# Main-loop work redistributed: adjacency-to-mask conversion on ScalarE through a steep Sigmoid, tile finishing on VectorE, finishing buffers placed in w_fold

A Trainium2 kernel in raw Bass, reviewed for correctness before it was run.

## The reference

~~~python
import numpy as np
import jax
import jax.numpy as jnp
def _softmax(x, axis=-1):
    return jax.nn.softmax(x, axis=axis)
def _gelu(x):
    return jax.nn.gelu(x, approximate=True)
def _silu(x):
    return jax.nn.silu(x)
def _sigmoid(x):
    return jax.nn.sigmoid(x)
def _layernorm(x, axis=-1, eps=1e-05):
    m = jnp.mean(x, axis=axis, keepdims=True)
    v = jnp.var(x, axis=axis, keepdims=True)
    return (x - m) / jnp.sqrt(v + eps)
def _scatter_add(tgt, idx, src, axis=0):
    return tgt.at[idx].add(src)
def _segment_sum(src, seg, n):
    return jax.ops.segment_sum(src, seg, n)
kernel_name = 'mk_adj_preln_d1_adj_r2_3eb7bd'
def setup_inputs(seed: int=0):
    np.random.seed(seed)
    _w = jnp.asarray
    def _rec_inputs():
        import jax
        import jax.numpy as jnp
        _gk = jax.random.key(seed)
        x = -0.0002928 + 1 * jax.random.normal(jax.random.fold_in(_gk, 1), (4096, 256), jnp.float32)
        _w = (1.0 + jnp.arange(4096, dtype=jnp.float32)) ** (-0.5)
        _w = _w / _w.mean()
        _pij = jnp.clip(0.000976562 * _w[:, None] * _w[None, :], 0.0, 1.0)
        _a = jax.random.uniform(jax.random.fold_in(_gk, 2), (4096, 4096)) < _pij
        adj = _a.astype(jnp.int32)
        return (x, adj)
    x, adj = _rec_inputs()
    def _L0_gnn_setup():
        import jax, jax.numpy as jnp
        import numpy as np
        N, D_IN, D_OUT = (4096, 256, 256)
        key = jax.random.key(seed)
        ks = jax.random.split(key, 8)
        scale_in = 1.0 / np.sqrt(D_IN)
        scale_cat = 1.0 / np.sqrt(2 * D_OUT)
        return {'x': jax.random.normal(ks[0], (N, D_IN), dtype=jnp.float32), 'adj': jax.random.randint(ks[1], (N, N), 0, 2, dtype=jnp.int32), 'W_self': jax.random.uniform(ks[2], (D_IN, D_OUT), jnp.float32, -scale_in, scale_in), 'b_self': jax.random.uniform(ks[3], (D_OUT,), jnp.float32, -scale_in, scale_in), 'W_nb': jax.random.uniform(ks[4], (D_IN, D_OUT), jnp.float32, -scale_in, scale_in), 'b_nb': jax.random.uniform(ks[5], (D_OUT,), jnp.float32, -scale_in, scale_in), 'W_comb': jax.random.uniform(ks[6], (2 * D_OUT, D_OUT), jnp.float32, -scale_cat, scale_cat), 'b_comb': jax.random.uniform(ks[7], (D_OUT,), jnp.float32, -scale_cat, scale_cat)}
    _L0_gnn_all = _L0_gnn_setup()
    _L0_gnn_in = {k: v for k, v in _L0_gnn_all.items() if k in ('W_self', 'b_self', 'W_nb', 'b_nb', 'W_comb', 'b_comb')}
    del _L0_gnn_all
    return {'x': x, 'adj': adj, 'L0_gnn_W_self': _L0_gnn_in['W_self'], 'L0_gnn_b_self': _L0_gnn_in['b_self'], 'L0_gnn_W_nb': _L0_gnn_in['W_nb'], 'L0_gnn_b_nb': _L0_gnn_in['b_nb'], 'L0_gnn_W_comb': _L0_gnn_in['W_comb'], 'L0_gnn_b_comb': _L0_gnn_in['b_comb']}
def reference(x, adj, L0_gnn_W_self, L0_gnn_b_self, L0_gnn_W_nb, L0_gnn_b_nb, L0_gnn_W_comb, L0_gnn_b_comb):
    import jax
    import jax.numpy as jnp
    def _L0_gnn_ref(x, adj, W_self, b_self, W_nb, b_nb, W_comb, b_comb):
        import jax, jax.numpy as jnp
        import numpy as np
        N, D_IN, D_OUT = (4096, 256, 256)
        mask = (adj > 0).astype(x.dtype)
        deg = jnp.sum(mask, axis=1, keepdims=True)
        agg = mask @ x / jnp.maximum(deg, 1.0)
        self_f = x @ W_self + b_self
        nb_f = agg @ W_nb + b_nb
        combined = jnp.concatenate([self_f, nb_f], axis=-1)
        out = combined @ W_comb + b_comb
        return jax.nn.relu(out)
    h = jnp.maximum(_layernorm(x, axis=-1), 0.0)
    x = x + _L0_gnn_ref(h, adj, L0_gnn_W_self, L0_gnn_b_self, L0_gnn_W_nb, L0_gnn_b_nb, L0_gnn_W_comb, L0_gnn_b_comb)
    return x
_drawn_inputs = setup_inputs
def setup_inputs(seed=0):
    import zlib
    import numpy as np
    out = dict(_drawn_inputs(seed))
    spreads = {}
    factors = {'L0_gnn_b_self': 5.977, 'L0_gnn_b_nb': 5.284, 'L0_gnn_b_comb': 3.14}
    for name, (base, spread) in spreads.items():
        noise = np.random.default_rng([zlib.crc32(name.encode()), seed]).standard_normal(out[name].shape)
        drawn = base * np.exp(spread * noise) if base else spread * noise
        out[name] = jnp.asarray(drawn.astype(out[name].dtype))
    for name, factor in factors.items():
        out[name] = (out[name] * factor).astype(out[name].dtype)
    return out
~~~

## The kernel before

This version passed the check below.

~~~python
from contextlib import ExitStack
import concourse.bass as bass
from concourse import mybir
ALU = mybir.AluOpType
ACT = mybir.ActivationFunctionType
F32 = mybir.dt.float32
F16 = mybir.dt.float16
I32 = mybir.dt.int32
P = 128
EPS = 1e-5
LIMIT = 1024.0
MAGNITUDE = 0x7FFFFFFF
EXPONENT = 0x7F800000
INVERSE = 254 << 23
TINY = 1e-30
GROUP = 4
BODY = 8
LEVELS = 5
MASKS = 4
RAWS = 2 * MASKS
Z_BANKS = 4
WARM_UP = 10
def gnn_kernel(nc, x, adj_t, w_self_t, w_nb_t, w_comb, b_hidden, b_comb, out):
    N, D = x.shape
    T = N // P
    KC = D // P
    HALF = T * P // 2
    x_dram = x.rearrange("(p t) d -> p t d", p=P)
    out_dram = out.rearrange("(p t) d -> p t d", p=P)
    with ExitStack() as ctx:
        def sb(name, shape, dt):
            return ctx.enter_context(nc.sbuf_tensor(name, shape, dt))
        def psum(name, shape, dt):
            return ctx.enter_context(nc.psum_tensor(name, shape, dt))
        def sem(name):
            return ctx.enter_context(nc.semaphore(name))
        x_sb = sb("x_sb", [P, T, D], F32)
        s_sb = sb("s_sb", [P, T, D], F32)
        z = sb("z", [P, T, 2 * D], F16)
        raw = sb("raw", [P, RAWS, HALF], I32)
        mask = sb("mask", [P, MASKS, 2 * HALF], F16)
        mask_halves = mask[:, :, :].rearrange("p s (e n) -> p (s e) n", e=2)
        w_fold = sb("w_fold", [P, KC, 2 * D], F32)
        unscale = sb("unscale", [P, D], F32)
        bias = sb("bias", [P, D], F32)
        ident = sb("ident", [P, P], F32)
        ones = sb("ones", [P, P], F32)
        ones_column = sb("ones_column", [P, 1], F16)
        h_space = sb("h_space", [P, 4, D], F32)
        h = h_space[:, 0:2, :]
        h_t = h_space[:, 2:4, :].rearrange("p b (c n) -> p b c n", c=KC)
        block_sums = h_space[:, :, :].rearrange("p b n -> p (b n)").bitcast(F16)
        counts = sb("counts", [P, 2, P], F16)
        moments = sb("moments", [P, GROUP, 6], F32)
        mean_sum = sb("mean_sum", [P, GROUP], F32)
        mean_gap = sb("mean_gap", [P, GROUP], F32)
        square_sum = sb("square_sum", [P, GROUP], F32)
        within = sb("within", [P, GROUP], F32)
        between = sb("between", [P, GROUP], F32)
        var_eps = sb("var_eps", [P, GROUP], F32)
        std = sb("std", [P, GROUP], F32)
        r0 = sb("r0", [P, GROUP], F32)
        newton_a = sb("newton_a", [P, GROUP], F32)
        newton_b = sb("newton_b", [P, GROUP], F32)
        rstd = sb("rstd", [P, 2, GROUP], F32)
        shift = sb("shift", [P, 2, GROUP], F32)
        deg = sb("deg", [P, 1], F32)
        rdeg = sb("rdeg", [P, 1], F32)
        low_sum = sb("low_sum", [P, D], F32)
        whole_sum = sb("whole_sum", [P, D], F32)
        pre = sb("pre", [P, D], F32)
        b_cols = sb("b_cols", [P, 2 * KC], F32)
        w_stage = mask[:, MASKS - 1, :].bitcast(F32)
        ws_t = w_stage[:, 0:KC * D].rearrange("p (c n) -> p c n", c=KC)
        wn_t = w_stage[:, KC * D:2 * KC * D].rearrange("p (c n) -> p c n", c=KC)
        wc = w_stage[:, 2 * KC * D:4 * KC * D].rearrange("p (c n) -> p c n", c=2 * KC)
        stage2 = mask[:, MASKS - 2, :].bitcast(F32)
        abs_wn = stage2[:, 0:KC * D].rearrange("p (c n) -> p c n", c=KC)
        b_wide = stage2[:, KC * D:KC * D + 2 * KC * P].rearrange("p (c n) -> p c n", c=2 * KC)
        b_comb_bc = stage2[:, 5 * D:6 * D]
        share = stage2[:, 6 * D:7 * D]
        rescale = stage2[:, 7 * D:8 * D]
        acc = [psum(f"acc{i}", [P, 512], F32) for i in range(2)]
        ps_ht = [psum(f"ps_ht{i}", [P, 512], F32) for i in range(2)]
        ps_zs = [psum(f"ps_zs{i}", [P, 512], F32) for i in range(Z_BANKS)]
        ps_wn, ps_ws = ps_zs[0:KC], ps_zs[KC:2 * KC]
        ps_colsum, ps_bias = acc
        ps_deg = ps_ht
        x_landed = [sem(f"x_landed{i}") for i in range(2)]
        wn_landed = sem("wn_landed")
        ws_landed = sem("ws_landed")
        biases_landed = sem("biases_landed")
        early_landed = [sem(f"early_landed{i}") for i in range(2)]
        raw_landed = [sem(f"raw_landed{i}") for i in range(RAWS)]
        ident_zero = sem("ident_zero")
        ident_ready = sem("ident_ready")
        ones_ready = sem("ones_ready")
        b_wide_ready = sem("b_wide_ready")
        wn_folded = sem("wn_folded")
        ws_folded = sem("ws_folded")
        ws_ready = sem("ws_ready")
        abs_ready = sem("abs_ready")
        colsum_ready = sem("colsum_ready")
        share_ready = sem("share_ready")
        unscale_ready = sem("unscale_ready")
        rescale_ready = sem("rescale_ready")
        bias_summed = sem("bias_summed")
        bias_ready = sem("bias_ready")
        wn_ready = sem("wn_ready")
        moments_ready = sem("moments_ready")
        sums_ready = sem("sums_ready")
        parts_ready = sem("parts_ready")
        var_ready = sem("var_ready")
        std_ready = sem("std_ready")
        r0_ready = sem("r0_ready")
        newton_a_ready = sem("newton_a_ready")
        newton_b_ready = sem("newton_b_ready")
        rstd_ready = sem("rstd_ready")
        shift_ready = sem("shift_ready")
        h_ready = sem("h_ready")
        ht_in_psum = sem("ht_in_psum")
        ht_ready = sem("ht_ready")
        zs_in_psum = sem("zs_in_psum")
        zs_copied = sem("zs_copied")
        zs_taken = sem("zs_taken")
        bias_added = sem("bias_added")
        converted = sem("converted")
        tile_summed = sem("tile_summed")
        counts_step = [sem(f"counts_step{i}") for i in range(LEVELS)]
        deg_ready = sem("deg_ready")
        rdeg_ready = sem("rdeg_ready")
        low_sum_ready = sem("low_sum_ready")
        whole_sum_ready = sem("whole_sum_ready")
        scaled_ready = sem("scaled_ready")
        pre_ready = sem("pre_ready")
        relu_ready = sem("relu_ready")
        out_ready = sem("out_ready")
        stored = sem("stored")
        def row(tensor, t):
            if isinstance(t, int):
                return tensor[:, t, :]
            return tensor[:, bass.ds(t, 1), :].rearrange("p a n -> p (a n)")
        block = ctx.enter_context(nc.Block())
        @block.sync
        def _(sp):
            def load_x(group):
                tiles = slice(group * GROUP, (group + 1) * GROUP)
                sp.dma_start(x_sb[:, tiles, :], x_dram[:, tiles, :]).then_inc(x_landed[group % 2], 16)
            wc_dram = w_comb.rearrange("(c p) n -> p c n", p=P)
            sp.dma_start(wn_t, w_nb_t.rearrange("(c p) n -> p c n", p=P)).then_inc(wn_landed, 16)
            sp.dma_start(wc[:, KC:2 * KC, :], wc_dram[:, KC:2 * KC, :]).then_inc(wn_landed, 16)
            load_x(0)
            sp.dma_start(b_cols[:, :], b_hidden).then_inc(biases_landed, 16)
            sp.dma_start(b_comb_bc, b_comb.broadcast_to([P, D])).then_inc(biases_landed, 16)
            sp.dma_start(ws_t, w_self_t.rearrange("(c p) n -> p c n", p=P)).then_inc(ws_landed, 16)
            sp.dma_start(wc[:, 0:KC, :], wc_dram[:, 0:KC, :]).then_inc(ws_landed, 16)
            load_x(1)
            for group in range(2, T // GROUP):
                sp.wait_ge(x_landed[group % 2], 16 * (group // 2))
                load_x(group)
            for half in range(RAWS):
                if half >= 2:
                    sp.wait_ge(early_landed[half % 2], 16 * (half // 2))
                sp.dma_start(raw[:, half, :], adj_t[half]).then_inc(early_landed[half % 2], 16)
            with sp.Fori(1, T // MASKS) as turn:
                for slot in range(RAWS):
                    sp.wait_ge(converted, turn * RAWS + (slot + 1 - RAWS))
                    sp.dma_start(raw[:, slot, :],
                                 adj_t[bass.ds(turn * RAWS + slot, 1)].rearrange("a p n -> p (a n)")
                                 ).then_inc(raw_landed[slot], 16)
        @block.gpsimd
        def _(pool):
            nc.gpsimd.memset(ident[:], 0.0).then_inc(ident_zero, 1)
            pool.wait_ge(ident_zero, 1)
            nc.gpsimd.affine_select(out=ident[:], in_=ident[:], compare_op=ALU.not_equal, fill=1.0, base=0,
                                    pattern=[[-1, P]], channel_multiplier=1).then_inc(ident_ready, 1)
            pool.wait_ge(ones_ready, 1)
            pool.wait_ge(biases_landed, 2 * 16)
            for c in range(2 * KC):
                last = nc.gpsimd.tensor_scalar(b_wide[:, c, :], ones[:], b_cols[:, c:c + 1], None, ALU.mult)
            last.then_inc(b_wide_ready, 1)
            pool.wait_ge(bias_ready, 1)
            def add_bias(t):
                pool.wait_ge(zs_copied, t + 1)
                nc.gpsimd.tensor_tensor(row(s_sb, t), row(s_sb, t), bias[:], ALU.add).then_inc(bias_added, 1)
            with pool.Fori(0, T) as t:
                add_bias(t)
            pool.wait_ge(bias_added, T)
            with pool.Fori(0, T) as t:
                pool.wait_ge(scaled_ready, t + 1)
                nc.gpsimd.tensor_tensor(pre[:], pre[:], row(s_sb, t), ALU.add).then_inc(pre_ready, 1)
                pool.wait_ge(relu_ready, t + 1)
                nc.gpsimd.tensor_tensor(row(x_sb, t), row(x_sb, t), pre[:], ALU.add).then_inc(out_ready, 1)
        @block.scalar
        def _(act):
            def normalise(t, k):
                pair, q = k // GROUP, k % GROUP
                nc.scalar.activation(h[:, k % 2, :], row(x_sb, t), ACT.Relu, bias=shift[:, pair, q:q + 1],
                                     scale=rstd[:, pair, q:q + 1]).then_inc(h_ready, 1)
            def take_ht(t, b):
                act.wait_ge(ht_in_psum, t + 1)
                nc.scalar.copy(h_t[:, b].rearrange("p c n -> p (c n)"), ps_ht[b][:, 0:D]).then_inc(ht_ready, 1)
            def copy_zs(t, b):
                act.wait_ge(zs_in_psum, t + 1)
                nc.scalar.copy(row(z, t)[:, 0:D], ps_zs[b][:, 0:D])
                nc.scalar.copy(row(s_sb, t), ps_zs[b][:, D:2 * D]).then_inc(zs_copied, 1)
            def deviation(group):
                act.wait_ge(var_ready, group + 1)
                nc.scalar.activation(std[:], var_eps[:], ACT.Sqrt).then_inc(std_ready, 1)
            def step(t, k):
                first = T if not isinstance(t, int) else t
                if k % GROUP == 0:
                    act.wait_ge(shift_ready, t + GROUP)
                if first >= 2:
                    act.wait_ge(ht_in_psum, t - 1)
                normalise(t, k)
                if first >= 3:
                    act.wait_ge(zs_in_psum, t - 2)
                if first >= 1:
                    take_ht(t - 1, (k - 1) % 2)
                if first >= 2:
                    copy_zs(t - 2, (k - 2) % Z_BANKS)
            deviation(0)
            step(0, 0)
            act.wait_ge(ws_folded, 1)
            for c in range(KC):
                last = nc.scalar.copy(w_fold[:, c, D:2 * D], ps_ws[c][:, 0:D])
            last.then_inc(ws_ready, 1)
            step(1, 1)
            step(2, 2)
            deviation(1)
            for t in range(3, BODY - 1):
                step(t, t)
            with act.Fori(1, T // BODY) as turn:
                deviation(turn * 2)
                step(turn * BODY - 1, BODY - 1)
                for k in range(0, 3):
                    step(turn * BODY + k, k)
                deviation(turn * 2 + 1)
                for k in range(3, BODY - 1):
                    step(turn * BODY + k, k)
            step(T - 1, BODY - 1)
            act.wait_ge(zs_in_psum, T - 2)
            take_ht(T - 1, 1)
            copy_zs(T - 2, (T - 2) % Z_BANKS)
            copy_zs(T - 1, (T - 1) % Z_BANKS)
            def finish(t, b):
                act.wait_ge(tile_summed, t + 1)
                nc.scalar.copy(low_sum[:], acc[b][:, D:2 * D]).then_inc(low_sum_ready, 1)
                act.wait_ge(pre_ready, t + 1)
                nc.scalar.activation(pre[:], pre[:], ACT.Relu).then_inc(relu_ready, 1)
            with act.Fori(0, T // MASKS - 1) as turn:
                for k in range(MASKS):
                    finish(turn * MASKS + k, k % 2)
                act.wait_ge(out_ready, (turn + 1) * MASKS)
                act.dma_start(out_dram[:, bass.ds(turn * MASKS, MASKS), :],
                              x_sb[:, bass.ds(turn * MASKS, MASKS), :]).then_inc(stored, 16)
            for t in range(T - MASKS, T):
                finish(t, t % 2)
                act.wait_ge(out_ready, t + 1)
                act.dma_start(out_dram[:, t, :], x_sb[:, t, :]).then_inc(stored, 16)
            act.wait_ge(stored, 16 * (T // MASKS - 1 + MASKS))
        @block.vector
        def _(dve):
            def variance(group):
                for q in range(GROUP):
                    last = nc.vector.bn_stats(moments[:, q, :], row(x_sb, group * GROUP + q))
                last.then_inc(moments_ready, 1)
                dve.wait_ge(moments_ready, group + 1)
                nc.vector.tensor_tensor(mean_sum[:], moments[:, :, 1], moments[:, :, 4], ALU.add)
                nc.vector.tensor_tensor(mean_gap[:], moments[:, :, 1], moments[:, :, 4], ALU.subtract)
                nc.vector.tensor_tensor(square_sum[:], moments[:, :, 2], moments[:, :, 5],
                                        ALU.add).then_inc(sums_ready, 1)
                dve.wait_ge(sums_ready, group + 1)
                nc.vector.tensor_scalar(within[:], square_sum[:], 1.0 / D, EPS, ALU.mult, ALU.add)
                nc.vector.scalar_tensor_tensor(out=between[:], in0=mean_gap[:], scalar=0.25, in1=mean_gap[:],
                                               op0=ALU.mult, op1=ALU.mult).then_inc(parts_ready, 1)
                dve.wait_ge(parts_ready, group + 1)
                nc.vector.tensor_tensor(var_eps[:], within[:], between[:], ALU.add).then_inc(var_ready, 1)
            def normaliser(group, pair, peeled):
                dve.wait_ge(std_ready, group + 1)
                nc.vector.reciprocal(r0[:], std[:]).then_inc(r0_ready, 1)
                dve.wait_ge(r0_ready, group + 1)
                nc.vector.tensor_tensor(newton_a[:], var_eps[:], r0[:], ALU.mult).then_inc(newton_a_ready, 1)
                dve.wait_ge(newton_a_ready, group + 1)
                nc.vector.scalar_tensor_tensor(out=newton_b[:], in0=newton_a[:], scalar=-0.5, in1=r0[:],
                                               op0=ALU.mult, op1=ALU.mult).then_inc(newton_b_ready, 1)
                dve.wait_ge(newton_b_ready, group + 1)
                if not peeled:
                    dve.wait_ge(h_ready, (group - 1) * GROUP)
                nc.vector.scalar_tensor_tensor(out=rstd[:, pair, :], in0=newton_b[:], scalar=1.5, in1=r0[:],
                                               op0=ALU.add, op1=ALU.mult).then_inc(rstd_ready, 1)
                dve.wait_ge(rstd_ready, group + 1)
                nc.vector.scalar_tensor_tensor(out=shift[:, pair, :], in0=mean_sum[:], scalar=-0.5,
                                               in1=rstd[:, pair, :], op0=ALU.mult,
                                               op1=ALU.mult).then_inc(shift_ready, GROUP)
            def low_part(t, b):
                dve.wait_ge(zs_copied, t + 1)
                nc.vector.tensor_tensor(row(z, t)[:, D:2 * D], ps_zs[b][:, 0:D], row(z, t)[:, 0:D],
                                        ALU.subtract).then_inc(zs_taken, 1)
            def to_mask(half):
                nc.vector.tensor_scalar(row(mask_halves, half), row(raw, half), 0, None,
                                        ALU.is_gt).then_inc(converted, 1)
            nc.vector.memset(ones_column[:], 1.0)
            nc.vector.memset(ones[:], 1.0).then_inc(ones_ready, 1)
            dve.wait_ge(x_landed[0], 16)
            variance(0)
            dve.wait_ge(wn_folded, 1)
            for c in range(KC):
                last = nc.vector.tensor_scalar(abs_wn[:, c, :].bitcast(I32), ps_wn[c][:, 0:D].bitcast(I32),
                                               MAGNITUDE, None, ALU.bitwise_and)
            last.then_inc(abs_ready, 1)
            normaliser(0, 0, True)
            dve.wait_ge(colsum_ready, 1)
            nc.vector.tensor_scalar(share, ps_colsum[:, 0:D], TINY, 1.0 / LIMIT,
                                    ALU.max, ALU.mult).then_inc(share_ready, 1)
            dve.wait_ge(share_ready, 1)
            nc.vector.tensor_scalar(unscale[:].bitcast(I32), share.bitcast(I32), EXPONENT, None,
                                    ALU.bitwise_and).then_inc(unscale_ready, 1)
            dve.wait_ge(unscale_ready, 1)
            nc.vector.tensor_scalar(rescale.bitcast(I32), unscale[:].bitcast(I32), -1.0, float(INVERSE),
                                    ALU.mult, ALU.add).then_inc(rescale_ready, 1)
            dve.wait_ge(rescale_ready, 1)
            for c in range(KC):
                last = nc.vector.tensor_tensor(w_fold[:, c, 0:D], ps_wn[c][:, 0:D], rescale, ALU.mult)
            last.then_inc(wn_ready, 1)
            dve.wait_ge(bias_summed, 1)
            nc.vector.tensor_tensor(bias[:], ps_bias[:, 0:D], b_comb_bc, ALU.add).then_inc(bias_ready, 1)
            dve.wait_ge(x_landed[1], 16)
            variance(1)
            normaliser(1, 1, True)
            for t in range(0, GROUP - 1):
                low_part(t, t % Z_BANKS)
            dve.wait_ge(early_landed[0], 16)
            to_mask(0)
            with dve.Fori(1, T // BODY) as turn:
                dve.wait_ge(x_landed[0], turn * 16 + 16)
                variance(turn * 2)
                normaliser(turn * 2, 0, False)
                dve.wait_ge(early_landed[1], turn * 16)
                to_mask(turn * 2 - 1)
                for t in range(-GROUP - 1, -1):
                    low_part(turn * BODY + t, t % Z_BANKS)
                dve.wait_ge(x_landed[1], turn * 16 + 16)
                variance(turn * 2 + 1)
                normaliser(turn * 2 + 1, 1, False)
                dve.wait_ge(early_landed[0], turn * 16 + 16)
                to_mask(turn * 2)
                for t in range(-1, GROUP - 1):
                    low_part(turn * BODY + t, t % Z_BANKS)
            for t in range(T - GROUP - 1, T):
                low_part(t, t % Z_BANKS)
            dve.wait_ge(early_landed[1], 16 * RAWS // 2)
            to_mask(RAWS - 1)
            def count(t, k):
                for level in range(LEVELS):
                    width = HALF >> level
                    if level == 0:
                        left, right = mask[:, k, 0:HALF], mask[:, k, HALF:2 * HALF]
                    else:
                        dve.wait_ge(counts_step[level - 1], t + 1)
                        left, right = block_sums[:, 0:width], block_sums[:, width:2 * width]
                    target = block_sums[:, 0:width] if level < LEVELS - 1 else counts[:, k % 2, :]
                    nc.vector.tensor_tensor(target, left, right, ALU.add).then_inc(counts_step[level], 1)
            def finish(t, b):
                dve.wait_ge(tile_summed, t + 1)
                nc.vector.tensor_scalar(deg[:], ps_deg[b][:, 0:1], 1.0, None, ALU.max).then_inc(deg_ready, 1)
                dve.wait_ge(low_sum_ready, t + 1)
                nc.vector.tensor_tensor(whole_sum[:], acc[b][:, 0:D], low_sum[:], ALU.add).then_inc(whole_sum_ready, 1)
                dve.wait_ge(deg_ready, t + 1)
                nc.vector.reciprocal(rdeg[:], deg[:]).then_inc(rdeg_ready, 1)
                dve.wait_ge(rdeg_ready, t + 1)
                dve.wait_ge(whole_sum_ready, t + 1)
                if not isinstance(t, int) or t > 0:
                    dve.wait_ge(out_ready, t)
                nc.vector.scalar_tensor_tensor(out=pre[:], in0=whole_sum[:], scalar=rdeg[:], in1=unscale[:],
                                               op0=ALU.mult, op1=ALU.mult).then_inc(scaled_ready, 1)
            def replace(turn, k):
                for slot in (2 * k, 2 * k + 1):
                    dve.wait_ge(raw_landed[slot], turn * 16 + 16)
                    to_mask(slot)
            def main_turn(turn, last):
                for k in range(MASKS):
                    t = turn * MASKS + k
                    count(t, k)
                    finish(t, k % 2)
                    if not last:
                        replace(turn, k)
            main_turn(0, False)
            with dve.Fori(1, T // MASKS - 1) as turn:
                main_turn(turn, False)
            main_turn(T // MASKS - 1, True)
        @block.tensor
        def _(pe):
            pe.wait_ge(ones_ready, 1)
            for _ in range(WARM_UP):
                nc.tensor.matmul(ps_bias[:, 0:P], ones[:], ones[:], start=True, stop=True)
            def fold(w_t, offset, target, c):
                for m in range(KC):
                    last = nc.tensor.matmul(target[c][:, 0:D], w_t[:, m, c * P:(c + 1) * P], wc[:, offset + m, :],
                                            start=(m == 0), stop=(m == KC - 1))
                return last
            pe.wait_ge(wn_landed, 2 * 16)
            for c in range(KC):
                last = fold(wn_t, KC, ps_wn, c)
            last.then_inc(wn_folded, 1)
            pe.wait_ge(ws_landed, 2 * 16)
            fold(ws_t, 0, ps_ws, 0)
            pe.wait_ge(abs_ready, 1)
            for c in range(KC):
                last = nc.tensor.matmul(ps_colsum[:, 0:D], ones[:], abs_wn[:, c, :],
                                        start=(c == 0), stop=(c == KC - 1))
            last.then_inc(colsum_ready, 1)
            fold(ws_t, 0, ps_ws, 1).then_inc(ws_folded, 1)
            pe.wait_ge(b_wide_ready, 1)
            for c in range(2 * KC):
                last = nc.tensor.matmul(ps_bias[:, 0:D], b_wide[:, c, :], wc[:, c, :],
                                        start=(c == 0), stop=(c == 2 * KC - 1))
            last.then_inc(bias_summed, 1)
            pe.wait_ge(ident_ready, 1)
            def transpose_h(t, b):
                pe.wait_ge(h_ready, t + 1)
                for c in range(KC):
                    last = nc.tensor.transpose(ps_ht[b][:, c * P:(c + 1) * P], h[:, b, c * P:(c + 1) * P], ident[:])
                last.then_inc(ht_in_psum, 1)
            def products(t, b, bank):
                pe.wait_ge(ht_ready, t + 1)
                for c in range(KC):
                    last = nc.tensor.matmul(ps_zs[bank][:, :], h_t[:, b, c, :], w_fold[:, c, :],
                                            start=(c == 0), stop=(c == KC - 1))
                last.then_inc(zs_in_psum, 1)
            def project(turn):
                peeled = isinstance(turn, int)
                for k in range(BODY):
                    t = turn * BODY + k
                    if not peeled or k >= 2:
                        pe.wait_ge(ht_ready, t - 1)
                    transpose_h(t, k % 2)
                    if peeled and k == 1:
                        pe.wait_ge(wn_ready, 1)
                        pe.wait_ge(ws_ready, 1)
                    if not peeled or k > Z_BANKS:
                        pe.wait_ge(zs_taken, t - Z_BANKS)
                    if not peeled or k >= 1:
                        products(t - 1, (k - 1) % 2, (k - 1) % Z_BANKS)
            project(0)
            with pe.Fori(1, T // BODY) as turn:
                project(turn)
            pe.wait_ge(zs_taken, T - Z_BANKS)
            products(T - 1, 1, (T - 1) % Z_BANKS)
            def sum_tile(t, k):
                peeled = isinstance(t, int)
                b = k % 2
                if not peeled or k >= 2:
                    pe.wait_ge(scaled_ready, t - 1)
                for j in range(T):
                    if j % (T // 2) == 0:
                        pe.wait_ge(converted, t * 2 + (1 + j // (T // 2)))
                    if peeled and k == 0 and j >= T - GROUP - 1:
                        pe.wait_ge(zs_taken, j + 1)
                    last = nc.tensor.matmul(acc[b][:, :], mask[:, k, j * P:(j + 1) * P], z[:, j, :],
                                            start=(j == 0), stop=(j == T - 1))
                pe.wait_ge(counts_step[LEVELS - 1], t + 1)
                nc.tensor.matmul(ps_deg[b][:, 0:1], counts[:, b, :], ones_column[:],
                                 start=True, stop=True).then_inc(tile_summed, 1)
            for k in range(MASKS):
                sum_tile(k, k)
            with pe.Fori(1, T // MASKS) as turn:
                for k in range(MASKS):
                    sum_tile(turn * MASKS + k, k)
def kernel(x, adj, L0_gnn_W_self, L0_gnn_b_self, L0_gnn_W_nb, L0_gnn_b_nb, L0_gnn_W_comb, L0_gnn_b_comb):
    import numpy as np
    import concourse.bacc as bacc
    from concourse.bass_utils import run_bass_kernel_spmd
    x, adj = np.asarray(x), np.asarray(adj)
    N, D = x.shape
    T, KC = N // P, D // P
    adj_t = adj.reshape(P, T, P, 2, T // 2).transpose(1, 3, 2, 4, 0).reshape(2 * T, P, N // 2)
    columns = [np.asarray(b).reshape(KC, P).T for b in (L0_gnn_b_self, L0_gnn_b_nb)]
    arrays = {
        "x": x,
        "adj_t": adj_t,
        "w_self_t": np.asarray(L0_gnn_W_self).T,
        "w_nb_t": np.asarray(L0_gnn_W_nb).T,
        "w_comb": np.asarray(L0_gnn_W_comb),
        "b_hidden": np.concatenate(columns, axis=1),
        "b_comb": np.asarray(L0_gnn_b_comb).reshape(1, D),
    }
    arrays = {name: np.ascontiguousarray(a) for name, a in arrays.items()}
    nc = bacc.Bacc("TRN2", target_bir_lowering=False, num_devices=1)
    ins = [nc.dram_tensor(name, a.shape, mybir.dt.from_np(a.dtype), kind="ExternalInput").ap()
           for name, a in arrays.items()]
    out = nc.dram_tensor("out", (N, D), F32, kind="ExternalOutput").ap()
    gnn_kernel(nc, *ins, out)
    return run_bass_kernel_spmd(nc, [arrays], core_ids=[0]).results[0]["out"]
~~~

## The change

In the aggregation phase the change moves the int32-to-fp16 mask conversion from VectorE to ScalarE. It uses Sigmoid(64·adj − 32), which rounds to exactly 0 or 1 in fp16. VectorE takes over the rest of each tile's epilogue: adding the self term, the relu and the residual add, the last two fused into one `scalar_tensor_tensor`. This removes the VectorE–GpSimd–ScalarE round trips per tile. The finishing buffers reuse `w_fold`, which is dead after the projection, and VectorE's main loop becomes a single unpeeled loop.

~~~diff
--- before.py
+++ after.py
@@ -17,8 +17,9 @@
 BODY = 8
 LEVELS = 5
 MASKS = 4
 RAWS = 2 * MASKS
+STEEP = 32.0
 Z_BANKS = 4
 WARM_UP = 10
 def gnn_kernel(nc, x, adj_t, w_self_t, w_nb_t, w_comb, b_hidden, b_comb, out):
     N, D = x.shape
@@ -50,8 +51,10 @@
         h = h_space[:, 0:2, :]
         h_t = h_space[:, 2:4, :].rearrange("p b (c n) -> p b c n", c=KC)
         block_sums = h_space[:, :, :].rearrange("p b n -> p (b n)").bitcast(F16)
         counts = sb("counts", [P, 2, P], F16)
+        low_sum, whole_sum = w_fold[:, 0, 0:D], w_fold[:, 0, D:2 * D]
+        scaled, pre = w_fold[:, 1, 0:D], w_fold[:, 1, D:2 * D]
         moments = sb("moments", [P, GROUP, 6], F32)
         mean_sum = sb("mean_sum", [P, GROUP], F32)
         mean_gap = sb("mean_gap", [P, GROUP], F32)
         square_sum = sb("square_sum", [P, GROUP], F32)
@@ -65,11 +68,9 @@
         rstd = sb("rstd", [P, 2, GROUP], F32)
         shift = sb("shift", [P, 2, GROUP], F32)
         deg = sb("deg", [P, 1], F32)
         rdeg = sb("rdeg", [P, 1], F32)
-        low_sum = sb("low_sum", [P, D], F32)
-        whole_sum = sb("whole_sum", [P, D], F32)
-        pre = sb("pre", [P, D], F32)
+        steep_bias = sb("steep_bias", [P, 1], F32)
         b_cols = sb("b_cols", [P, 2 * KC], F32)
         w_stage = mask[:, MASKS - 1, :].bitcast(F32)
         ws_t = w_stage[:, 0:KC * D].rearrange("p (c n) -> p c n", c=KC)
         wn_t = w_stage[:, KC * D:2 * KC * D].rearrange("p (c n) -> p c n", c=KC)
@@ -91,8 +92,9 @@
         ws_landed = sem("ws_landed")
         biases_landed = sem("biases_landed")
         early_landed = [sem(f"early_landed{i}") for i in range(2)]
         raw_landed = [sem(f"raw_landed{i}") for i in range(RAWS)]
+        steep_bias_ready = sem("steep_bias_ready")
         ident_zero = sem("ident_zero")
         ident_ready = sem("ident_ready")
         ones_ready = sem("ones_ready")
         b_wide_ready = sem("b_wide_ready")
@@ -132,9 +134,8 @@
         low_sum_ready = sem("low_sum_ready")
         whole_sum_ready = sem("whole_sum_ready")
         scaled_ready = sem("scaled_ready")
         pre_ready = sem("pre_ready")
-        relu_ready = sem("relu_ready")
         out_ready = sem("out_ready")
         stored = sem("stored")
         def row(tensor, t):
             if isinstance(t, int):
@@ -169,8 +170,9 @@
                                  adj_t[bass.ds(turn * RAWS + slot, 1)].rearrange("a p n -> p (a n)")
                                  ).then_inc(raw_landed[slot], 16)
         @block.gpsimd
         def _(pool):
+            nc.gpsimd.memset(steep_bias[:], -STEEP).then_inc(steep_bias_ready, 1)
             nc.gpsimd.memset(ident[:], 0.0).then_inc(ident_zero, 1)
             pool.wait_ge(ident_zero, 1)
             nc.gpsimd.affine_select(out=ident[:], in_=ident[:], compare_op=ALU.not_equal, fill=1.0, base=0,
                                     pattern=[[-1, P]], channel_multiplier=1).then_inc(ident_ready, 1)
@@ -184,14 +186,8 @@
                 pool.wait_ge(zs_copied, t + 1)
                 nc.gpsimd.tensor_tensor(row(s_sb, t), row(s_sb, t), bias[:], ALU.add).then_inc(bias_added, 1)
             with pool.Fori(0, T) as t:
                 add_bias(t)
-            pool.wait_ge(bias_added, T)
-            with pool.Fori(0, T) as t:
-                pool.wait_ge(scaled_ready, t + 1)
-                nc.gpsimd.tensor_tensor(pre[:], pre[:], row(s_sb, t), ALU.add).then_inc(pre_ready, 1)
-                pool.wait_ge(relu_ready, t + 1)
-                nc.gpsimd.tensor_tensor(row(x_sb, t), row(x_sb, t), pre[:], ALU.add).then_inc(out_ready, 1)
         @block.scalar
         def _(act):
             def normalise(t, k):
                 pair, q = k // GROUP, k % GROUP
@@ -243,21 +239,26 @@
             act.wait_ge(zs_in_psum, T - 2)
             take_ht(T - 1, 1)
             copy_zs(T - 2, (T - 2) % Z_BANKS)
             copy_zs(T - 1, (T - 1) % Z_BANKS)
-            def finish(t, b):
+            def take_low_sum(t, b):
                 act.wait_ge(tile_summed, t + 1)
-                nc.scalar.copy(low_sum[:], acc[b][:, D:2 * D]).then_inc(low_sum_ready, 1)
-                act.wait_ge(pre_ready, t + 1)
-                nc.scalar.activation(pre[:], pre[:], ACT.Relu).then_inc(relu_ready, 1)
+                nc.scalar.copy(low_sum, acc[b][:, D:2 * D]).then_inc(low_sum_ready, 1)
+            def to_mask(turn, k):
+                for slot in (2 * k, 2 * k + 1):
+                    act.wait_ge(raw_landed[slot], turn * 16 + 16)
+                    nc.scalar.activation(mask_halves[:, slot, :], raw[:, slot, :], ACT.Sigmoid, bias=steep_bias[:],
+                                         scale=2 * STEEP).then_inc(converted, 1)
+            act.wait_ge(steep_bias_ready, 1)
             with act.Fori(0, T // MASKS - 1) as turn:
                 for k in range(MASKS):
-                    finish(turn * MASKS + k, k % 2)
+                    take_low_sum(turn * MASKS + k, k % 2)
+                    to_mask(turn, k)
                 act.wait_ge(out_ready, (turn + 1) * MASKS)
                 act.dma_start(out_dram[:, bass.ds(turn * MASKS, MASKS), :],
                               x_sb[:, bass.ds(turn * MASKS, MASKS), :]).then_inc(stored, 16)
             for t in range(T - MASKS, T):
-                finish(t, t % 2)
+                take_low_sum(t, t % 2)
                 act.wait_ge(out_ready, t + 1)
                 act.dma_start(out_dram[:, t, :], x_sb[:, t, :]).then_inc(stored, 16)
             act.wait_ge(stored, 16 * (T // MASKS - 1 + MASKS))
         @block.vector
@@ -352,8 +353,9 @@
                 low_part(t, t % Z_BANKS)
             dve.wait_ge(early_landed[1], 16 * RAWS // 2)
             to_mask(RAWS - 1)
             def count(t, k):
+                dve.wait_ge(converted, t * 2 + 2)
                 for level in range(LEVELS):
                     width = HALF >> level
                     if level == 0:
                         left, right = mask[:, k, 0:HALF], mask[:, k, HALF:2 * HALF]
@@ -365,32 +367,24 @@
             def finish(t, b):
                 dve.wait_ge(tile_summed, t + 1)
                 nc.vector.tensor_scalar(deg[:], ps_deg[b][:, 0:1], 1.0, None, ALU.max).then_inc(deg_ready, 1)
                 dve.wait_ge(low_sum_ready, t + 1)
-                nc.vector.tensor_tensor(whole_sum[:], acc[b][:, 0:D], low_sum[:], ALU.add).then_inc(whole_sum_ready, 1)
+                nc.vector.tensor_tensor(whole_sum, acc[b][:, 0:D], low_sum, ALU.add).then_inc(whole_sum_ready, 1)
                 dve.wait_ge(deg_ready, t + 1)
                 nc.vector.reciprocal(rdeg[:], deg[:]).then_inc(rdeg_ready, 1)
                 dve.wait_ge(rdeg_ready, t + 1)
                 dve.wait_ge(whole_sum_ready, t + 1)
-                if not isinstance(t, int) or t > 0:
-                    dve.wait_ge(out_ready, t)
-                nc.vector.scalar_tensor_tensor(out=pre[:], in0=whole_sum[:], scalar=rdeg[:], in1=unscale[:],
+                nc.vector.scalar_tensor_tensor(out=scaled, in0=whole_sum, scalar=rdeg[:], in1=unscale[:],
                                                op0=ALU.mult, op1=ALU.mult).then_inc(scaled_ready, 1)
-            def replace(turn, k):
-                for slot in (2 * k, 2 * k + 1):
-                    dve.wait_ge(raw_landed[slot], turn * 16 + 16)
-                    to_mask(slot)
-            def main_turn(turn, last):
+                dve.wait_ge(scaled_ready, t + 1)
+                nc.vector.tensor_tensor(pre, scaled, row(s_sb, t), ALU.add).then_inc(pre_ready, 1)
+                dve.wait_ge(pre_ready, t + 1)
+                nc.vector.scalar_tensor_tensor(out=row(x_sb, t), in0=pre, scalar=0.0, in1=row(x_sb, t),
+                                               op0=ALU.max, op1=ALU.add).then_inc(out_ready, 1)
+            with dve.Fori(0, T // MASKS) as turn:
                 for k in range(MASKS):
-                    t = turn * MASKS + k
-                    count(t, k)
-                    finish(t, k % 2)
-                    if not last:
-                        replace(turn, k)
-            main_turn(0, False)
-            with dve.Fori(1, T // MASKS - 1) as turn:
-                main_turn(turn, False)
-            main_turn(T // MASKS - 1, True)
+                    count(turn * MASKS + k, k)
+                    finish(turn * MASKS + k, k % 2)
         @block.tensor
         def _(pe):
             pe.wait_ge(ones_ready, 1)
             for _ in range(WARM_UP):
~~~

## The check

The check is the build for the chip, then a run in the instruction-level simulator with its race detector on. The run must end, and the outputs must be finite and agree with the reference within bounds. The ways it can end:

A. it passes
B. a data race: two accesses to the same memory (SBUF, PSUM or DRAM) that nothing orders, a PSUM bank conflict among them
C. a semaphore race: a wait that different increments can meet, or an increment or clear that is not ordered with a wait and can change what the wait sees
D. deadlock or hang: instructions wait on each other for ever, whether the build finds the cycle, the simulator stops, or the run times out
E. NaN or inf turns up in an output or on the way
F. wrong values: finite, but they differ from the reference by more than the check allows
G. a read of memory that was never written or still holds another tile's data, or an access out of bounds
H. the build refuses the kernel: no space, an operand or instruction that the hardware rules do not allow, or a check of the builder such as low-precision accumulation
I. the chip stops the program with an error

## The review, before the run

T = 32, MASKS = 4, RAWS = 8, D = 256.

**`s_sb`, the place of least trust.** There are three parties.
- ScalarE writes row t in `copy_zs` and increments `zs_copied`.
- GpSimd rewrites the row in place: `nc.gpsimd.tensor_tensor(row(s_sb, t), row(s_sb, t), bias[:], ALU.add).then_inc(bias_added, 1)`.
- VectorE now reads it in `finish`: `nc.vector.tensor_tensor(pre, scaled, row(s_sb, t), ALU.add)`.

Before the change the reader was GpSimd itself, behind `pool.wait_ge(bias_added, T)`. The diff deletes that wait along with the GpSimd loop and puts no `bias_added` wait on VectorE.

The waits on VectorE's path to that read are `zs_copied` (low_part), `early_landed`, `converted`, `counts_step`, `tile_summed`, `low_sum_ready`, `deg_ready`, `rdeg_ready`, `whole_sum_ready` and `scaled_ready`. `zs_copied >= 32` orders ScalarE's write only. It is also exactly what releases GpSimd's last add, so GpSimd and VectorE run as siblings after it.

An indirect order would need another GpSimd increment after the adds, or another engine's wait on `bias_added`. GpSimd's others are `steep_bias_ready`, `ident_zero`, `ident_ready` and `b_wide_ready`, all before the add loop. So `bias_added` counts to 32 and nobody waits on it. All 32 rows have an unordered write/read pair. In time the add probably finishes long before the read, so the values would likely be right, but a race detector looks for an ordering edge and there is none.

**`converted`, now incremented by two engines.** VectorE gives 1..8 early. ScalarE gives 9..64 over 7 turns of 8. ScalarE's first increment follows `tile_summed >= 1`, which follows `counts_step[4] >= 1`, which VectorE issues after `to_mask(RAWS - 1)`. The two sets are therefore ordered. PE and `count` need at most 64, and SP needs at most 56.

**`mask` reuse.** ScalarE overwrites slot k after `tile_summed >= t + 1`. That covers PE's matmuls and, through `counts_step`, VectorE's level-0 read. The new `dve.wait_ge(converted, t * 2 + 2)` covers the reverse direction. Safe.

**`raw` reuse.** SP turns 1..7 match ScalarE turns 0..6, which wait `raw_landed[slot]` at `turn * 16 + 16`. Each reload waits for the conversion of that slot's previous contents. Safe, with no cycle.

**`low_sum` reuse.** ScalarE writes tile t+1's value after `tile_summed >= t + 2`. That needs VectorE's `count(t+1)`, which comes after `finish(t)` in program order. Safe without the old `pre_ready` wait.

**`w_fold` aliases.** PE's last read is `products(T - 1)`, before any `tile_summed`. Both writers wait on `tile_summed`. The four 256-column slices are disjoint.

**PSUM.** VectorE reads `acc[b]` only after `low_sum_ready`, so the two readers do not collide. PE's reuse still waits `scaled_ready >= t - 1`.

**`scaled`, `pre`, `x_sb`.** VectorE's dependent reads each have a wait (`scaled_ready`, `pre_ready`). The later rewrites are on the same engine, behind its own `pre_ready` and `counts_step` waits, which cover the earlier reads. The output DMA waits `out_ready`.

**`steep_bias`.** It is written by a memset and waited on through `steep_bias_ready` before the first use.

**Deadlock.** `count(4)` needs 10 conversions. ScalarE supplies them after tile 0, with loads that SP issued from early counts. ScalarE's `out_ready` wait needs nothing further from ScalarE.

**Numerics.** Sigmoid(−32) is about 1.3e-14, which is 0 in fp16, and Sigmoid(32) rounds to 1. `max(pre, 0) + x` is the right epilogue. An int32 ScalarE input is a small build risk.

**Bounds.** Rows, slots and slices stay inside their tensors.

The unordered GpSimd/VectorE access to `s_sb` is the one suspicion no line closes.

Chances: A 4%, B 87%, C 2%, D 1%, E 1%, F 1%, G 1%, H 3%, I 0%.
Forecast: B.

## The result

The version failed with a data race.

~~~text
RaceCondition: Single-core race (core 0)
READ(s_sb) without proper synchronization with prior op WRITE(s_sb) which is Pool instruction #13, but this READ is only synchronized with Pool instructions through #12.
Prior Instruction I-194 :  PL TensorTensor out=[dt.float32@s_sb_set:R[Pool_tmp_199][[8192, 128], [1, 256]]] in=[dt.float32@s_sb_set:R[Pool_tmp_199][[8192, 128], [1, 256]], dt.float32@bias_set:[[256, 128], [1, 256]]] op=AluOpType.add  update:S[bias_added]++1
Current Instruction I-982 : DVE TensorTensor out=[dt.float32@w_fold_set+768:[[1024, 128], [1, 256]]] in=[dt.float32@w_fold_set+512:[[1024, 128], [1, 256]], dt.float32@s_sb_set:R[DVE_tmp_987][[8192, 128], [1, 256]]] op=AluOpType.add  update:S[pre_ready]++1
~~~

## The repair

A later version passed the same check. Against the failing version:

~~~diff
--- before.py
+++ after.py
@@ -380,6 +380,7 @@
                 dve.wait_ge(pre_ready, t + 1)
                 nc.vector.scalar_tensor_tensor(out=row(x_sb, t), in0=pre, scalar=0.0, in1=row(x_sb, t),
                                                op0=ALU.max, op1=ALU.add).then_inc(out_ready, 1)
+            dve.wait_ge(bias_added, T)
             with dve.Fori(0, T // MASKS) as turn:
                 for k in range(MASKS):
                     count(turn * MASKS + k, k)
~~~

## Why

**The fault.** GpSimd rewrites each row of `s_sb` in place in its projection-phase loop: `nc.gpsimd.tensor_tensor(row(s_sb, t), row(s_sb, t), bias[:], ALU.add).then_inc(bias_added, 1)`. Before the change the only later reader was GpSimd itself, behind `pool.wait_ge(bias_added, T)`. The change moves that reader to VectorE: `nc.vector.tensor_tensor(pre, scaled, row(s_sb, t), ALU.add).then_inc(pre_ready, 1)`. It deletes the GpSimd loop and its wait and puts no wait on `bias_added` anywhere else. The counter still climbs to 32, but no engine looks at it.

**Why nothing else orders the pair.** VectorE does pass `dve.wait_ge(zs_copied, t + 1)` for every row in `low_part`. That semaphore is incremented by ScalarE after it writes `s_sb`. It orders the copy before the read, and it is also what releases the GpSimd add. The add and the read are therefore two independent successors of the same event.

The waits inside `finish` come from PE (`tile_summed`), ScalarE (`low_sum_ready`) and VectorE itself. GpSimd's remaining increments are `steep_bias_ready`, `ident_zero`, `ident_ready` and `b_wide_ready`, all issued before the add loop. Through them VectorE can know, directly or by way of PE and ScalarE, only that GpSimd has got as far as that earlier work.

**The message.** The prior write is I-194, the Pool add with `update:S[bias_added]++1`. The current read is I-982, the VectorE add with `update:S[pre_ready]++1`. The tool says the write is Pool instruction #13 and the read is "only synchronized with Pool instructions through #12". VectorE's knowledge of Pool stops just short of the add, which fits increments that end before the loop. Both rows are addressed by registers, so the message does not name the trip. By the code, all 32 rows lack the edge.

**The repair.** It adds one line, `dve.wait_ge(bias_added, T)`, before VectorE's aggregation `Fori`. GpSimd's loop runs T = 32 trips with one increment each, so the value 32 is reached only when every add has completed. VectorE issues all its `s_sb` reads after this wait in its own stream, so one wait covers every row and every turn.

This is a real ordering edge, so it cures the fault and does more than quiet the checker. The repaired version passed.

The wait adds no cycle. The last add needs `bias_ready`, which VectorE has already issued. It also needs `zs_copied` at 32, which rests on PE's `products(T - 1, ...)`. Those need `zs_taken` at 28, and VectorE issues all 32 of them in `low_part` before it reaches the new line.

**What has nothing to do with it.** The Sigmoid conversion, `converted` being incremented by two engines, the `w_fold` aliases, the fused relu and residual, and the unpeeled loop all stay unchanged in the version that passed.

**Not settled.** No output of the failing version is shown, so whether its values were right is unknown. A per-row `dve.wait_ge(bias_added, t + 1)` inside `finish`, ahead of the `s_sb` read, would also order each pair by the same reasoning; not run.

## On a chip

The Trainium skill's architecture overview says that engines run in parallel and are ordered only by semaphores, so on a chip too nothing would hold VectorE's read back until the add has landed; a read that came first would miss the bias for that row and give a wrong result without an error. By the code, the first reads come only after PE has summed a whole tile, so the adds would probably have finished by then. No chip run is shown.

## The review in hindsight

The review forecast B and named the pair, the buffer and the missing edge. The deciding step was to take the moved read, list the semaphores on VectorE's path, and note that "`zs_copied >= 32` orders ScalarE's write only. It is also exactly what releases GpSimd's last add".

It then closed the indirect route by listing GpSimd's other increments and finding them "all before the add loop". That matches the tool's statement that VectorE was synchronized with Pool only through the instruction before the write.

It also kept the likely timing ("the add probably finishes long before the read") apart from the question of an ordering edge, so the long gap did not count as safety. The areas it marked safe, and the int32 ScalarE input it called a small build risk, are all unchanged in the version that passed.

Its list of VectorE's waits leaves out some earlier ones, such as `bias_summed`. The argument does not depend on that list, because it rests on what GpSimd increments.

## What to carry to other kernels

When an operation moves from one engine to another, list every buffer it reads and find a wait on the new engine for the last writer of each; a wait deleted with the old code may have been the only one. A semaphore that is still incremented but no longer waited on is a quick sign of such a lost edge. A wait on an earlier writer of the same buffer does not cover an in-place update that the same event releases on a third engine.
